# A change to a kernel

A Trainium2 kernel in raw Bass. Each change is traced through the code before it is run; then its result is given, and at the end why.

## The inputs

From the reference program:

~~~python
kernel_name = 'mk_decoder_postln_d2_seqx_r8_d99d10'
~~~

The reference program's inputs, by name, type and shape:

~~~text
x: float32 [64, 128, 128]
ctx_1024: float32 [64, 77, 128]
fside_BxSxS2_0: float32 [64, 128, 77]
mask_BxSxS2_ik1: int32 [64, 128, 77]
L0_attn_fw_Win: float32 [128, 512]
L0_attn_fw_convw: float32 [256, 4]
L0_attn_fw_convb: float32 [256]
L0_attn_fw_Wx: float32 [256, 40]
L0_attn_fw_Wdt: float32 [8, 256]
L0_attn_fw_bdt: float32 [256]
L0_attn_fw_Alog: float32 [256, 16]
L0_attn_fw_D: float32 [256]
L0_attn_fw_Wout: float32 [256, 128]
L0_attn_bw_Win: float32 [128, 512]
L0_attn_bw_convw: float32 [256, 4]
L0_attn_bw_convb: float32 [256]
L0_attn_bw_Wx: float32 [256, 40]
L0_attn_bw_Wdt: float32 [8, 256]
L0_attn_bw_bdt: float32 [256]
L0_attn_bw_Alog: float32 [256, 16]
L0_attn_bw_D: float32 [256]
L0_attn_bw_Wout: float32 [256, 128]
L0_attn_fwn_w: float32 [128]
L0_attn_fwn_b: float32 [128]
L0_attn_fin_w: float32 [128]
L0_attn_fin_b: float32 [128]
L0_attn_ff_W1: float32 [128, 256]
L0_attn_ff_b1: float32 [256]
L0_attn_ff_W2: float32 [256, 128]
L0_attn_ff_b2: float32 [128]
L0_xattn_wq_k: float32 [128, 128]
L0_xattn_wq_b: float32 [128]
L0_xattn_wk_k: float32 [128, 128]
L0_xattn_wk_b: float32 [128]
L0_xattn_wv_k: float32 [128, 128]
L0_xattn_wv_b: float32 [128]
L0_xattn_wo_k: float32 [128, 128]
L0_xattn_wo_b: float32 [128]
L0_ffn_ln1_g: float32 [128]
L0_ffn_ln1_b: float32 [128]
L0_ffn_ln2_g: float32 [128]
L0_ffn_ln2_b: float32 [128]
L0_ffn_wq: float32 [128, 128]
L0_ffn_bq: float32 [128]
L0_ffn_wk: float32 [128, 128]
L0_ffn_bk: float32 [128]
L0_ffn_wv: float32 [128, 128]
L0_ffn_bv: float32 [128]
L0_ffn_wo: float32 [128, 128]
L0_ffn_bo: float32 [128]
L0_ffn_gate_w: float32 [128, 8]
L0_ffn_gate_b: float32 [8]
L0_ffn_w1: float32 [8, 128, 512]
L0_ffn_b1: float32 [8, 512]
L0_ffn_w2: float32 [8, 512, 128]
L0_ffn_b2: float32 [8, 128]
L1_attn_Wq: float32 [128, 128]
L1_attn_Wk: float32 [128, 128]
L1_attn_Wv: float32 [128, 128]
L1_attn_Wo: float32 [128, 128]
L1_attn_qn_w: float32 [8]
L1_attn_kn_w: float32 [8]
L1_xattn_wq_w: float32 [128, 128]
L1_xattn_wq_b: float32 [128]
L1_xattn_wk_w: float32 [128, 128]
L1_xattn_wk_b: float32 [128]
L1_xattn_wv_w: float32 [128, 128]
L1_xattn_wv_b: float32 [128]
L1_xattn_wo_w: float32 [128, 128]
L1_xattn_wo_b: float32 [128]
L1_ffn_clip_x: float32 [1]
L1_ffn_clip_down: float32 [1]
L1_ffn_w_gate: float32 [352, 128]
L1_ffn_w_up: float32 [352, 128]
L1_ffn_w_down: float32 [128, 352]
~~~

## The kernel

This version passes the check below. Parts that the changes do not touch are left out, as marked.

~~~python
from contextlib import ExitStack
import numpy as np
import concourse.bass as bass
from concourse import mybir
F32 = mybir.dt.float32
BF16 = mybir.dt.bfloat16
I32 = mybir.dt.int32
ALU = mybir.AluOpType
ACT = mybir.ActivationFunctionType
AX = mybir.AxisListType
P = 128
B, S, D = 64, 128, 128
S2 = 77
H, DH = 16, 8
GB = 4
NG = B // GB
# ... lines 17 to 20 left out
        self.sem, self.per = sem, per
    def at(self, t, j=0):
        v = t * self.per + j
        return max(v, 0) if isinstance(v, int) else v
class Chain:
    def __init__(self, sem):
        self.sem, self.base, self.n = sem, 0, 0
# ... lines 28 to 46 left out
    chain.start(base + chain.n)
    tail(eng, chain)
def attention(nc, const, banks, tag, x_in, x_out, wq, wk, wv, wo, scale, bq=None, bk=None, bv=None, bo=None,
              ctx=None, mask=None, gate=None, ln=None, rms=None, normed=True):
    sk = S if ctx is None else S2
    kt = GB * sk
    PARTS, ROWS = 3, 6 * DH
    K_TIMES = (3, 2, 1)
    VC, VT = 16, 32
    VW = H // 2 * VC
    TURNS = NG // 2
# ... lines 58 to 73 stand in the diff
    nu = {u: n for n, u in enumerate(uses)}
# ... lines 75 to 80 stand in the diff
        def sem(name, per=1):
            return Count(nc.alloc_semaphore(f"{tag}_{name}"), per)
        dram_q = nc.dram_tensor(f"{tag}_q_parts", (2, PARTS, P, GT), BF16, kind="Internal").ap()
        dram_k = nc.dram_tensor(f"{tag}_k_parts", (2, sum(K_TIMES), P, kt), BF16, kind="Internal").ap()
        w = sb("w", [P, 4, D])
        bqk = sb("bqk", [P, 2])
        bvb = sb("bvb", [P, D])
        bor = sb("bor", [1, D])
        lnw = sb("lnw", [P, 2, D])
        xp = sb("xp", [P, 2, GB, D])
        xr = sb("xr", [P, 2, GB, D])
        cx = sb("cx", [P, GB, D]) if ctx is not None else None
        mi = sb("mi", [P, GB, S2], I32) if mask is not None else None
        neg = sb("neg", [P, 2, GB, S2]) if mask is not None else None
        gp = sb("gp", [P, 2, GB, S2]) if gate is not None else None
        xn = sb("xn", [P, GB, D]) if ln is not None else None
        xT = sb("xT", [P, GT])
        cT = sb("cT", [P, kt]) if ctx is not None else xT
        qf = sb("qf", [P, 2, GT])
        qr = sb("qr", [P, 2, GT])
        qp = sb("qp", [P, 2, PARTS, GT], BF16)
        qtok = sb("qtok", [P, 2, GB, D]) if rms else None
        sq = sb("sq", [P, 2, GB * D]) if rms else None
        ms = sb("ms", [P, 3, 2, GB * H]) if rms else None
        eps = sb("eps", [P, 1]) if rms else None
        Qs = sb("Qs", [P, 2, H, GT], BF16)
        Ks = sb("Ks", [P, 2, H, kt], BF16)
        vS = sb("vS", [P, 2, GB, D])
        vB = sb("vB", [P, 2, H, VT])
        sm = sb("sm", [P, 2, H, S2]) if mask is not None else None
        den = sb("den", [P, 8, H]) if gate is not None else None
        nm = sb("nm", [P, 2, 3, H])
        nmp = sb("nmp", [P, 2, PARTS, H], BF16)
        nmT = sb("nmT", [P, 2, S], BF16)
        pT = sb("pT", [P, 2, H, S])
        ou = sb("ou", [P, 2, S])
        rden = sb("rden", [P, H])
        on = sb("on", [P, D])
        oT = sb("oT", [P, S])
        r = sb("r", [P, 2, D])
        stat = sb("stat", [P, 2, 8])
        var = sb("var", [P, 2, 2])
        lst = sb("lst", [P, GB, 8]) if ln is not None else None
        lvar = sb("lvar", [P, 2, GB]) if ln is not None else None
        s_w = sem("weights"); s_setup = sem("setup"); s_zero = sem("zeroed"); s_xp = sem("x_loaded"); s_xr = [sem(f"residual_loaded{l}", 16) for l in range(2)]
        s_xpfree = sem("x_used"); s_pb = sem("proj_written", NU); s_pf = sem("proj_evacuated", NU)
        s_hi = sem("hi_ready", 2); s_r1 = sem("rest1_ready", 2)
        s_mid = sem("mid_ready", 2); s_lo = sem("lo_ready", 2)
        s_ps = sem("parts_stored", 16 * (PARTS + 1)); s_stk = sem("stack_loaded", 16 * (PARTS + 1))
        s_ln = sem("front_var", 1); s_lp = sem("front_pow", 1); s_xn = sem("front_norm", 1)
        s_neg = sem("neg_ready"); s_sq = sem("squares", 2); s_ms = sem("sums_of_squares", 2); s_rt = sem("roots"); s_qn = sem("qk_normed", 2)
        s_S = sem("scores", 4); s_Sf = sem("scores_used", 4); s_nmp = sem("max_parts"); s_T = sem("max_transposed")
        s_nmT = sem("max_rows"); s_st = sem("shifted", 4); s_e = sem("exp", 4)
        s_gp = [sem(f"gate_loaded{l}", 16) for l in range(2)]; s_tw = sem("weights_turned", 4); s_ev = sem("weights_copied", 4)
        s_mx = sem("row_maxima", 4) if mask is not None else None
        s_pg = sem("gated", 4); s_vb = sem("values_spread"); s_pv = sem("pv", 4); s_ou = sem("pv_evacuated")
        s_ot = sem("out_turned"); s_on = sem("out_normed"); s_o2 = sem("out_turned_back"); s_oT = sem("oT")
        s_y = sem("y"); s_r = sem("residual"); s_v = sem("var"); s_pw = sem("pow"); s_xo = sem("x_done") if normed else s_r
        s_store = sem("stored"); s_bq = sem("q_bias_scaled"); s_dve = nc.alloc_semaphore(f"{tag}_dve_done")
        s_pool = nc.alloc_semaphore(f"{tag}_pool_chain")
        s_step = nc.alloc_semaphore(f"{tag}_passed")
        s_use = s_st if gate is None else s_S
        bankS, bankT, bankO, bankP, bankM, bankY = banks[0:2], banks[2:4], banks[4], banks[5], banks[6], banks[7]
        bankMb = bankM.bitcast(BF16)
        NZ = 2 + (gate is None) + (sk < P)
        NW = sum(1 for t in (bq, bk, bv, bo) if t is not None) + 4 + (2 if ln is not None else 0) + (2 if rms else 0)
# ... lines 147 to 155 left out
        def _(sp):
# ... lines 157 to 164 left out
            if rms:
                for j, t in enumerate(rms):
# ... lines 167 to 171 left out
            if ln is not None:
                for j, t in enumerate(ln):
                    load_w(lnw[:, j, :], t.rearrange("(a d) -> a d", a=1).to_broadcast([P, D]))
            def load_x(g, par):
                sp.wait_ge(s_xpfree.sem, s_xpfree.at(g))
                sp.sem_inc(s_step, 1)
                sp.dma_start(xp[:, par], x_g[g]).then_inc(s_xp.sem, 16)
                if ctx is not None:
                    sp.dma_start(cx[0:S2], ctx.rearrange("(g b) t d -> g t b d", b=GB)[g]).then_inc(s_xp.sem, 16)
                if mask is not None:
                    sp.dma_start(mi[:], mask.rearrange("(g b) t d -> g t b d", b=GB)[g]).then_inc(s_xp.sem, 16)
            def load_gate(g, par):
                if gate is not None:
# ... lines 185 to 196 stand in the diff
                at = 0
# ... lines 198 to 203 stand in the diff
                for parts in K_TIMES:
                    fill(Qs[at * DH:(at + parts) * DH, par], dram_q[par, 0:parts])
                    at += parts
                fill(Ks[0:ROWS, par], dram_k[par])
            def residual(g, par):
                sp.wait_ge(s_store.sem, s_store.at((g - 1) * 16))
                sp.sem_inc(s_step, 1)
                sp.dma_start(xr[:, par], x_g[g]).then_inc(s_xr[par].sem, 16)
            def store(g, par):
                sp.wait_ge(s_xo.sem, s_xo.at((g + 1) * GB))
                sp.sem_inc(s_step, 1)
                sp.dma_start(o_g[g], xr[:, par]).then_inc(s_store.sem, 16)
# ... lines 216 to 234 stand in the diff
            turn(TURNS - 1, last=True)
            for l in range(2):
                store(NG - 2 + l, l)
            sp.wait_ge(s_store.sem, NG * 16)
        @block.tensor
        def _(pe):
            pe.wait_ge(s_w.sem, 16 * NW)
            def use(g, u):
                pe.wait_ge(s_pf.sem, s_pf.at(g, nu[u]))
            def done(ins):
                ins.then_inc(s_pb.sem, 1)
            def prep(u, g, par):
                use(g, u)
                if u == "x":
                    if ln is not None:
                        pe.wait_ge(s_xn.sem, s_xn.at(g + 1))
                    else:
                        pe.wait_ge(s_xp.sem, (g + 1) * 16 * LOADS)
                    for b in range(GB):
                        src = xn[:, b, :] if ln is not None else xp[:, par, b, :]
                        ins = pe.transpose(bankP[:, b * S:(b + 1) * S], src, ident[:])
                if u == "c":
                    for b in range(GB):
                        ins = pe.transpose(bankP[:, b * S2:(b + 1) * S2], cx[0:S2, b, :], ident[0:S2, 0:S2])
                if u == "q":
                    ins = pe.matmul(bankP[:], w[:, 0, :], xT[:], start=True, stop=True)
                if u == "k":
                    ins = pe.matmul(bankP[:, 0:kt], w[:, 1, :], cT[:], start=True, stop=True)
                if u in ("qt", "kt"):
                    for b in range(GB):
                        ins = pe.matmul(bankP[:, b * S:(b + 1) * S], xT[:, b * S:(b + 1) * S], w[:, 0 if u == "qt" else 1, :],
                                        start=True, stop=True)
                if u in ("qn", "kn"):
                    t = 0 if u == "qn" else 1
                    pe.wait_ge(s_qn.sem, s_qn.at(g, t + 1))
                    for b in range(GB):
                        ins = pe.transpose(bankP[:, b * S:(b + 1) * S], qtok[:, t, b, :], ident[:])
                if u == "v":
                    for b in range(GB):
                        ins = pe.matmul(bankP[0:sk, b * D:(b + 1) * D], cT[:, b * sk:(b + 1) * sk], w[:, 2, :],
                                        start=True, stop=True)
                done(ins)
            def scores(i, lb, c):
                b, l, q = 8 * i + lb, lb // GB, lb % GB
                if c == 0 and q == 0:
                    pe.wait_ge(s_stk.sem, s_stk.at(2 * i + l + 1))
                pe.wait_ge(s_Sf.sem, s_Sf.at(b, c + 1 - 2))
                for h in range(4):
                    hh = 4 * c + h
                    ins = pe.matmul(bankS[c % 2][:, h * sk:(h + 1) * sk], Qs[:, l, hh, q * S:(q + 1) * S],
                                    Ks[:, l, hh, q * sk:(q + 1) * sk], start=True, stop=True)
                ins.then_inc(s_S.sem, 1)
            def turn_max(b, lb):
                pe.wait_ge(s_nmp.sem, s_nmp.at(b + 1))
                pe.wait_ge(s_r.sem, s_r.at(b - 3))
                pe.sem_inc(s_step, 1)
                pe.transpose(bankMb[0:PARTS * H, 0:S], nmp[:, lb % 2].rearrange("p a h -> p (a h)"),
                             identb[:]).then_inc(s_T.sem, 1)
            def shifted(b, lb, c):
                l, q = lb // GB, lb % GB
# ... lines 295 to 309 left out
            def values(b, lb, c):
# ... lines 311 to 313 left out
                if gate is not None:
# ... lines 315 to 332 left out
            def out(b):
                pe.wait_ge(s_oT.sem, s_oT.at(b + 1))
                pe.wait_ge(s_r.sem, s_r.at(b))
                if gate is None:
# ... lines 337 to 341 left out
            def step(i, lb, c, live):
# ... lines 343 to 345 left out
                if gate is not None:
                    if live(1):
                        turn_weights(b - 1, (lb - 1) % 8, c)
                elif c == 0:
                    if live(2):
                        shifted(b - 2, (lb - 2) % 8, 3)
                    if live(1):
                        turn_max(b - 1, (lb - 1) % 8)
                elif live(1):
                    shifted(b - 1, (lb - 1) % 8, c - 1)
                if live(2):
                    values(b - 2, (lb - 2) % 8, c)
                if c == 1 and live(3):
                    turn_out(b - 3)
                if c == out_at and live(4):
                    out(b - 4)
# ... lines 362 to 378 stand in the diff
                turn(i)
            turn(TURNS - 1, last=True)
            for k in range(TAIL):
                for c in range(4):
                    step(TURNS, k, c, lambda n: k < n)
        @block.scalar
        def _(act):
            act.wait_ge(s_w.sem, 16 * NW)
            if rms or bq is not None:
                act.activation(bqk[:, 0:1], bqk[:, 0:1], ACT.Copy, scale=scale).then_inc(s_bq.sem, 1)
                act.wait_ge(s_bq.sem, 1)
# ... lines 390 to 392 left out
            def prep(u, g, par):
                if u == "x":
                    evac(g, "x", xT[:], bankP[:])
                if u == "c":
                    evac(g, "c", cT[:], bankP[:, 0:kt])
                if u in ("qt", "kt"):
                    t = 0 if u == "qt" else 1
                    act.wait_ge(s_pb.sem, s_pb.at(g, nu[u] + 1))
                    act.wait_ge(s_ms.sem, s_ms.at(g - 1, t + 1))
                    act.activation(sq[:, t, :], bankP[:], ACT.Square).then_inc(s_sq.sem, 1)
                    act.wait_ge(s_pf.sem, s_pf.at(g - 1, nu["qn" if t == 0 else "kn"] + 1))
                    evac(g, u, qtok[:, t].rearrange("p b d -> p (b d)"), bankP[:])
                if u in ("q", "k", "qn", "kn"):
                    t = 0 if u[0] == "q" else 1
                    n, bias = ((GT, bq), (kt, bk))[t]
                    act.wait_ge(s_lo.sem, s_lo.at(g - 1, t + 1))
                    k = {"scale": scale} if t == 0 else {}
                    if rms:
                        k = {"scale": bqk[:, t:t + 1]}
                    elif bias is not None:
                        k["bias"] = bqk[:, t:t + 1]
                    evac(g, u, qf[:, t, 0:n], bankP[:, 0:n], **k)
            def root(g):
                act.wait_ge(s_ms.sem, s_ms.at(g + 1))
                act.wait_ge(s_qn.sem, s_qn.at(g))
                act.activation(ms[:, 1], ms[:, 0], ACT.Sqrt, scale=1.0 / DH, bias=eps[:]).then_inc(s_rt.sem, 1)
# ... lines 419 to 431 left out
            def step(i, lb, c, live):
# ... lines 433 to 437 left out
                if gate is not None:
                    if c == 0 and live(1):
                        exp_rows(b - 1, (lb - 1) % 8, 3)
                    if c > 0 and live(0):
                        exp_rows(b, lb, c - 1)
                else:
                    if c == 0 and live(2):
                        exp(b - 2, (lb - 2) % 8, 3)
                    if c > 0 and live(1):
                        exp(b - 1, (lb - 1) % 8, c - 1)
                if c == 0 and live(4):
                    act.wait_ge(s_o2.sem, s_o2.at(b - 4 + 1))
# ... lines 450 to 473 stand in the diff
            turn(TURNS - 1, last=True)
            for k in range(TAIL):
                for c in range(4):
                    step(TURNS, k, c, lambda n: k < n)
        @block.vector
        def _(dve):
            dve.memset(Ks[:], 0.0).then_inc(s_zero.sem, 1)
            if gate is None:
                dve.memset(nmT[:], 0.0).then_inc(s_zero.sem, 1)
            if sk < P:
                dve.memset(pT[:], 0.0).then_inc(s_zero.sem, 1)
# ... lines 485 to 516 left out
            def squares(v, ch, g, t):
                v.wait_ge(s_sq.sem, s_sq.at(g, t + 1))
                v.wait_ge(s_rt.sem, s_rt.at(g))
                v.tensor_reduce(ms[:, 0, t, :].rearrange("p (b h) -> p b h", h=H),
                                sq[:, t, :].rearrange("p (b d h) -> p b h d", d=DH, h=H), AX.X, ALU.add).then_inc(s_ms.sem, 1)
            def rms_norm(v, ch, g):
                v.wait_ge(s_rt.sem, s_rt.at(g + 1))
                v.reciprocal(ms[:, 2], ms[:, 1]).then_inc(ch.sem, 1)
                v.wait_ge(ch.sem, ch.next())
                for t in range(2):
                    v.wait_ge(s_pf.sem, s_pf.at(g, nu["qt" if t == 0 else "kt"] + 1))
                    q4 = qtok[:, t].rearrange("p b (d h) -> p b d h", d=DH)
                    v.tensor_tensor(q4, q4, ms[:, 2, t, :].rearrange("p (b h) -> p b h", h=H).unsqueeze(2).to_broadcast([P, GB, DH, H]), ALU.mult).then_inc(s_qn.sem, 1)
            def high(v, ch, g, t):
                n = (GT, kt)[t]
                v.wait_ge(s_ps.sem, s_ps.at(g))
                v.wait_ge(s_pf.sem, s_pf.at(g, nu[(Q, K)[t]] + 1))
                v.tensor_copy(qp[:, t, 0, 0:n], qf[:, t, 0:n]).then_inc(s_hi.sem, 1)
            def middle(v, ch, g, t):
                n = (GT, kt)[t]
# ... lines 537 to 544 left out
                else:
                    ins = v.tensor_copy(vS[0:sk, par], src)
                ins.then_inc(s_pf.sem, 1)
            work = [(slot["v"] + later["v"], value_rows), (part_slot[0] + later["high"], lambda v, ch, g, par: high(v, ch, g, 0)),
                    (part_slot[1] + later["high"], lambda v, ch, g, par: high(v, ch, g, 1)),
                    (part_slot[0] + later["middle"], lambda v, ch, g, par: middle(v, ch, g, 0)),
                    (part_slot[1] + later["middle"], lambda v, ch, g, par: middle(v, ch, g, 1))]
            if ln is not None:
                work += [(norm_at[0], front_stats), (norm_at[1], front_norm)]
            if mask is not None:
                work += [(1, masks)]
# ... lines 556 to 562 stand in the diff
                v.wait_ge(s_S.sem, s_S.at(b, c + 1))
                if c == 0 and gate is None:
                    v.wait_ge(s_T.sem, s_T.at(b - 1))
                src = bankS[c % 2][:, 0:4 * sk].rearrange("p (h k) -> p h k", h=4)
                if mask is not None:
                    hs = slice(4 * c, 4 * c + 4)
                    if c == 0:
                        v.wait_ge(s_tw.sem, s_tw.at(b - 1))
                    v.tensor_tensor(sm[:, p, hs, :], src, neg[:, l, q, :].unsqueeze(1).to_broadcast([P, 4, S2]),
                                    ALU.add).then_inc(s_Sf.sem, 1)
                    v.wait_ge(s_Sf.sem, s_Sf.at(b, c + 1))
# ... lines 574 to 586 left out
            def maxima_rows(v, ch, b, lm):
                v.wait_ge(s_T.sem, s_T.at(b + 1))
                v.wait_ge(s_st.sem, s_st.at(b - 1))
                v.tensor_copy(nmT[0:PARTS * H, lm % 2, :], bankMb[0:PARTS * H, 0:S]).then_inc(s_nmT.sem, 1)
# ... lines 591 to 594 left out
            def weighted(v, ch, b, lm):
# ... lines 596 to 598 left out
                if gate is not None:
                    v.wait_ge(s_e.sem, s_e.at(b + 1))
                v.reciprocal(rden[:], o[:, :, DH] if gate is None else den[:, lm, :].rearrange("p (a u j) -> p a j u", a=2, u=2)).then_inc(ch.sem, 1)
                v.wait_ge(ch.sem, ch.next())
                v.tensor_tensor(heads(on[:]), o[:, :, 0:DH], rden[:].unsqueeze(2).to_broadcast([P, H, DH]),
# ... lines 604 to 622 left out
            def norm(v, ch, b, lm):
# ... lines 624 to 626 left out
            def step(v, ch, i, lb, c, live):
                b = 8 * i + lb
                if live(0):
                    maximum(v, ch, b, lb, c)
                    if c == 3 and gate is None:
                        split_maxima(v, ch, b, lb)
                if c == 0 and live(1) and gate is None:
                    maxima_rows(v, ch, b - 1, (lb - 1) % 8)
                if gate is not None:
                    if c == 0 and live(2):
                        weights_copied(v, ch, b - 2, (lb - 2) % 8, 3)
                    if c > 0 and live(1):
                        weights_copied(v, ch, b - 1, (lb - 1) % 8, c - 1)
                if c == 1 and normed and live(5):
                    norm(v, ch, b - 5, (lb - 5) % 8)
                if c == 2 and live(3):
                    weighted(v, ch, b - 3, (lb - 3) % 8)
# ... lines 644 to 660 stand in the diff
                        step(v, ch, TURNS, k, c, lambda n: k < n)
            of_seq = (4 if gate is None else 1) + (2 if normed else 0)
            of_group = (4 if ln is not None else 0) + (1 if rms else 0)
            looped(dve, s_dve, TURNS, 8 * of_seq + 2 * of_group, prologue, turn, tail)
        @block.gpsimd
        def _(pool):
            ins = pool.memset(vB[:], 0.0)
            ins.then_inc(s_pool, 1)
            pool.wait_ge(s_pool, 1)
            n = 1
            if gate is None:
                for p in range(2):
                    for half in range(2):
                        for u in range(2):
                            pool.memset(columns(vB[:, p], half, u, DH, 1), 1.0).then_inc(s_pool, 1)
                            n += 1
            if rms:
# ... lines 678 to 683 left out
            def front(g):
                if ln is not None:
# ... lines 686 to 688 left out
                else:
                    pool.wait_ge(s_pb.sem, s_pb.at(g, nu[turned] + 1))
                    if mask is not None:
                        pool.wait_ge(s_neg.sem, s_neg.at(g + 1))
                    pool.sem_inc(s_xpfree.sem, 1)
            def rest1(g, t):
                n = (GT, kt)[t]
                pool.wait_ge(s_hi.sem, s_hi.at(g, t + 1))
                pool.wait_ge(s_lo.sem, s_lo.at(g - 1, t + 1))
                pool.tensor_tensor(qr[:, t, 0:n], qf[:, t, 0:n], qp[:, t, 0, 0:n], ALU.subtract).then_inc(s_r1.sem, 1)
            def low(g, t):
                n = (GT, kt)[t]
                pool.wait_ge(s_mid.sem, s_mid.at(g, t + 1))
                pool.wait_ge(s_ps.sem, s_ps.at(g))
                pool.wait_ge(s_r1.sem, s_r1.at(g, t + 1))
                pool.tensor_tensor(qp[:, t, 2, 0:n], qr[:, t, 0:n], qp[:, t, 1, 0:n], ALU.subtract).then_inc(s_lo.sem, 1)
            turned = "c" if ctx is not None else "x"
            work = [(norm_at[0] + 1 if ln is not None else slot[turned] + 1, front),
                    (part_slot[0] + later["high"], lambda g: rest1(g, 0)), (part_slot[1] + later["high"], lambda g: rest1(g, 1)),
                    (part_slot[0] + later["middle"], lambda g: low(g, 0)), (part_slot[1] + later["middle"], lambda g: low(g, 1))]
            work.sort(key=lambda z: z[0])
            def spread(i, b, lm):
                l, q, p = lm // GB, lm % GB, lm % 2
                if q == 0:
                    g = 2 * i + l
                    pool.wait_ge(s_pf.sem, s_pf.at(g, nu["v"] + 1))
                pool.wait_ge(s_pv.sem, s_pv.at(b - 1))
                pool.sem_inc(s_step, 1)
                src = vS[0:sk, l, q, :].rearrange("p (a j u d) -> p a u j d", a=2, u=2, d=DH)
                for half in range(2):
                    for u in range(2):
                        ins = pool.tensor_copy(columns(vB[0:sk, p], half, u, 0, DH), src[:, half, u])
# ... lines 721 to 727 left out
            def step(i, lb, c, live):
                b = 8 * i + lb
                if gate is not None:
                    if c < 2 and live(1):
                        gated(b - 1, (lb - 1) % 8, c + 2, None)
                    if c >= 2 and live(0):
                        gated(b, lb, c - 2, (i + 1) * 16)
                if c == 1 and live(1):
                    spread(i if lb else i - 1, b - 1, (lb - 1) % 8)
                if c == 0 and normed and live(5):
                    lm = (lb - 5) % 8
                    pool.wait_ge(s_v.sem, s_v.at(b - 5 + 1))
                    pool.wait_ge(s_xo.sem, s_xo.at(b - 5 - 1))
                    pool.tensor_tensor(var[:, lm % 2, 1:2], var[:, lm % 2, 0:1], half_pow[:, 0:1], ALU.pow).then_inc(s_pw.sem, 1)
            def turn(i, first=False, last=False):
# ... lines 743 to 754 stand in the diff
            turn(TURNS - 1, last=True)
            for k in range(TAIL):
                for c in range(4):
                    step(TURNS, k, c, lambda n: k < n)
def experts(nc, const, banks, x, x1, y, a):
    E, F = 8, 512
    FT = F // P
    TURNS = NG // 2
    LOADS = 4
    TILES = B * S // P
    SORTED = TILES + E
# ... lines 766 to 771 left out
    with ExitStack() as st:
        def sb(name, shape, dt=F32):
            return st.enter_context(nc.sbuf_tensor(f"moe_{name}", shape, dt))
        def sem(name, per=1):
            return Count(nc.alloc_semaphore(f"moe_{name}"), per)
# ... lines 777 to 795 left out
        nv = sb("norm", [P, 2, 2, GB])
# ... lines 797 to 901 left out
        def _(pe):
            pe.wait_ge(s_set.sem, 1)
            pe.wait_ge(s_wf.sem, 16 * NWF)
            def front(g, l):
# ... lines 906 to 918 left out
            front(0, 0)
            front(1, 1)
            logits(0, 0)
            def turn_front(i):
                for l in range(2):
                    front(2 * i + l, l)
# ... lines 925 to 966 left out
            def turn(i, last=False):
                for l in range(2):
                    q = 2 * i + l
                    for j in range(GB):
                        if j + 1 < GB:
                            mids(q, l, j + 1)
                        elif not (last and l):
# ... lines 974 to 984 left out
        def _(act):
# ... lines 986 to 989 left out
            def front(g, l):
# ... lines 991 to 1025 left out
            front(0, 0)
            front(1, 1)
            copied(0, 0)
            with act.Fori(1, TURNS) as i:
                for l in range(2):
                    front(2 * i + l, l)
# ... lines 1032 to 1052 left out
        def _(dve):
# ... lines 1054 to 1068 left out
            def front(i, l):
# ... lines 1070 to 1172 left out
            for l in range(2):
                front(0, l)
            with dve.Fori(1, TURNS) as i:
                for l in range(2):
                    front(i, l)
# ... lines 1178 to 1197 left out
        def _(pool):
# ... lines 1199 to 1208 left out
            then(pool.affine_select(out=below[:], in_=below[:], compare_op=ALU.is_gt, fill=0.0, base=0,
# ... lines 1210 to 1265 left out
def mamba(nc, const, banks, x, y, a):
# ... lines 1267 to 1333 left out
    with ExitStack() as st:
        def sb(name, shape, dt=F32):
            return st.enter_context(nc.sbuf_tensor(f"m_{name}", shape, dt))
        def sem(name, per=1):
            return Count(nc.alloc_semaphore(f"m_{name}"), per)
# ... lines 1339 to 1386 left out
        s_u = sem("u"); s_tz = [sem(f"tanh_gate{c}") for c in range(NC)]; s_sz = sem("gate", 2); s_xd = sem("xd")
# ... lines 1388 to 1480 left out
        def _(pe):
# ... lines 1482 to 1562 left out
            def unit(g, l, d):
                n = 2 * g + d
                begins = not (isinstance(g, int) and n == 0)
                for k in range(SL):
# ... lines 1567 to 1570 left out
                    elif begins:
# ... lines 1572 to 1589 left out
        def _(act):
# ... lines 1591 to 1603 left out
            def prep(at, n, d, what):
# ... lines 1605 to 1662 left out
            def forward(at, g, l, what):
# ... lines 1664 to 1676 left out
                elif what == "f":
# ... lines 1678 to 1690 left out
            def work(at, what, g, l, d):
                if what == "o":
                    output(at, g if d else g - 1, 1 - d)
                elif what == "o_norm":
                    normed(nrm[:, 1 - d], nrm[:, 1 - d], 0, 2 * g + d - 1).then_inc(s_nrm.sem, 1)
                elif what in FF or what[:2] == "f_":
                    forward(at, g - 1, 1 - l, what)
                else:
                    prep(at, 2 * g + d + 1, 1 - d, what)
            def unit(g, l, d):
                for k in range(SL):
                    decay(2 * g + d, d, k)
                    for what in side(ACT_AT, g, d, k):
                        work(lambda name: use(g, d, name), what, g, l, d)
# ... lines 1705 to 1708 left out
            for what in ("xT", "c1", "c0", "z0", "z1", "xd", "move", "dt0", "dt1", "exp", "log"):
                prep(use_first, 0, 0, what)
            schedule(turn)(act)
            for d, names in ((0, ("o", "o_norm", "yT", "m0", "m1")), (1, ("f", "f_norm", "f_out"))):
                for what in names:
                    work(lambda name: use(NG, d, name), what, NG, 0, d)
        @block.vector
        def _(dve):
            def prep(v, ch, at, n, d, what):
                if what == "u":
                    v.wait_ge(s_cc.sem, s_cc.at(n + 1))
                    v.wait_ge(s_pf[6].sem, s_pf[6].at(at("c1")[1] + 1))
                    v.wait_ge(s_pf[7].sem, s_pf[7].at(at("c0")[1] + 1))
                    v.wait_ge(s_yd.sem, s_yd.at(n - 1))
                    v.scalar_tensor_tensor(u[:, d], tu[:], 1.0, cc[:], ALU.add, ALU.mult).then_inc(s_u.sem, 1)
                if what in ("z0", "z1"):
                    c = int(what[1])
                    k, m = at(what)
                    v.wait_ge(s_tz[c].sem, s_tz[c].at(n + 1))
                    v.wait_ge(s_yz.sem, s_yz.at(n - 1))
                    v.scalar_tensor_tensor(sz[:, d, c, :], tz[:, c, :], 1.0, banks[k], ALU.add, ALU.mult).then_inc(ch.sem, 1)
                    v.wait_ge(ch.sem, ch.next())
                    v.sem_inc(s_pf[k].sem, 1)
                    v.sem_inc(s_sz.sem, 1)
                if what == "split":
                    v.wait_ge(s_xd.sem, s_xd.at(n + 1))
                    v.wait_ge(s_Csh.sem, s_Csh.at(n))
                    v.wait_ge(s_C.sem, s_C.at(n - 1))
                    c = slice(CROW, CROW + NS)
                    v.tensor_copy(ch_hi[c, :], xd[c, :]).then_inc(s_hi.sem, 1)
                    v.wait_ge(s_hi.sem, s_hi.at(n + 1))
                    v.tensor_tensor(ch_r[c, :], xd[c, :], ch_hi[c, :], ALU.subtract).then_inc(ch.sem, 1)
                    v.wait_ge(ch.sem, ch.next())
                    v.tensor_copy(ch_mid[c, :], ch_r[c, :]).then_inc(s_mid.sem, 1)
                    v.wait_ge(s_mid.sem, s_mid.at(n + 1))
                    v.tensor_tensor(Cs[c, d, :], ch_r[c, :], ch_mid[c, :], ALU.subtract).then_inc(s_Cs.sem, 1)
                if what == "e":
                    v.wait_ge(s_w1.sem, s_w1.at(n + 1))
                    v.scalar_tensor_tensor(cc[:], tu[:], 1.0, cc[:], ALU.subtract, ALU.subtract).then_inc(s_e.sem, 1)
                if what == "dtu":
                    v.wait_ge(s_dr.sem, s_dr.at(n + 1))
                    v.wait_ge(s_dB.sem, s_dB.at(n - 1))
                    v.tensor_tensor(dtu[:, d], dt[:, d], u[:, d], ALU.mult).then_inc(s_dtu.sem, 1)
# ... lines 1752 to 1797 left out
            def prologue(v, ch):
# ... lines 1799 to 1809 left out
                for what in ("u", "z0", "z1", "split", "e", "dtu"):
                    prep(v, ch, use_first, 0, 0, what)
            def work(v, ch, at, what, i, g, l, d):
                if what in LAST:
                    post(v, ch, at, 2 * g + d - 1, g if d else g - 1, 1 - d, what)
                elif what[:2] == "f_":
                    forward(v, ch, at, g - 1, 1 - l, what, i if l else i - 1)
                else:
                    prep(v, ch, at, 2 * g + d + 1, 1 - d, what)
            def unit(v, ch, i, g, l, d):
                n = 2 * g + d
                for k in range(SL):
# ... lines 1822 to 1824 left out
                    elif not (isinstance(g, int) and n == 0):
                        times_C(v, n - 1, SL - 1)
                    for what in side(DVE_AT, g, d, k):
                        work(v, ch, lambda name: use(g, d, name), what, i, g, l, d)
# ... lines 1829 to 1832 left out
            def tail(v, ch):
                times_C(v, 2 * NG - 1, SL - 1)
                for d, names in ((0, ("y", "o_stats")), (1, ("f_stats", "f_affine"))):
                    for what in names:
                        work(v, ch, lambda name: use(NG, d, name), what, TURNS, NG, 0, d)
# ... lines 1838 to 1840 left out
        def _(pool):
# ... lines 1842 to 1851 left out
            then(pool.affine_select(out=flip[:], in_=flip[:], compare_op=ALU.not_equal, fill=1.0, base=-(P - 1),
                                    pattern=[[1, P]], channel_multiplier=1))
            then(pool.memset(selC[:], 0.0))
            for part in range(3):
                then(pool.affine_select(out=selC[:], in_=selC[:], compare_op=ALU.not_equal, fill=1.0, base=-32 * part,
# ... lines 1857 to 1860 left out
            def prep(n, d, what):
                if what == "dt":
                    pool.wait_ge(s_ln.sem, s_ln.at(n + 1))
                    pool.wait_ge(s_dA.sem, s_dA.at(n - 1))
                    pool.tensor_tensor(tu[:], tu[:], cc[:], ALU.subtract).then_inc(s_d1.sem, 1)
                    pool.wait_ge(s_d1.sem, s_d1.at(n + 1))
                    pool.tensor_tensor(dt[:, d], tu[:], tz[:], ALU.add).then_inc(s_dr.sem, 1)
                if what == "far":
                    pool.wait_ge(s_dtu.sem, s_dtu.at(n + 1))
                    pool.sem_inc(s_step, 1)
                    pool.memset(dt[:, d].rearrange("p c (b t) -> p (c b) t", t=S)[:, :, 0:1], FAR).then_inc(s_dt.sem, 1)
# ... lines 1872 to 1886 left out
            def work(what, g, d):
# ... lines 1888 to 1890 left out
                elif what == "o_pow":
                    power(0, n - 1)
                elif what == "f_pow":
                    power(1, g - 1)
                elif what == "out_pow":
                    power(2, g - 1)
                else:
                    prep(n + 1, 1 - d, what)
            def unit(g, d):
                for k in range(SL):
                    inputs(2 * g + d, g, d, k)
                    for what in side(POOL_AT, g, d, k):
                        work(what, g, d)
# ... lines 1904 to 1907 left out
            for what in ("dt", "far"):
                prep(0, 0, what)
            schedule(turn)(pool)
            for d, names in ((0, ("gated", "o_pow")), (1, ("f_pow", "out_pow"))):
                for what in names:
                    work(what, NG, d)
def quantized(nc, const, banks, x, y, a):
    I = 352
    IC = 3
# ... lines 1917 to 1922 left out
    with ExitStack() as st:
        def sb(name, shape, dt=F32):
            return st.enter_context(nc.sbuf_tensor(f"q_{name}", shape, dt))
        def sem(name, per=1):
            return Count(nc.alloc_semaphore(f"q_{name}"), per)
# ... lines 1928 to 1945 left out
        kt = sb("kt", [P, IC])
# ... lines 1947 to 2001 left out
        def _(pe):
# ... lines 2003 to 2019 left out
            def turned(g):
# ... lines 2021 to 2032 left out
            def turn(i, last=False):
                for l in range(2):
                    g = 2 * i + l
                    gate_up(g, l)
                    if not (last and l):
                        turned(g + 1)
            turned(0)
# ... lines 2040 to 2061 left out
        def _(act):
# ... lines 2063 to 2078 left out
            def tanh(g):
                for c in range(IC):
                    act.wait_ge(s_gu.sem, s_gu.at(g, c + 1))
                    act.wait_ge(s_h.sem, s_h.at(g - 1, c + 1))
                    act.activation(th[:, c, :], banks[2 + 2 * c], ACT.Tanh, scale=kt[:, c:c + 1]).then_inc(s_th.sem, 1)
# ... lines 2084 to 2119 left out
        def _(dve):
# ... lines 2121 to 2140 left out
            def prologue(v, ch):
# ... lines 2142 to 2170 left out
                v.tensor_scalar(kt[:], wscale[:, 0:IC], scl[:, 0:1], 0.5, ALU.mult, ALU.mult).then_inc(ch.sem, 1)
# ... lines 2172 to 2174 left out
                v.tensor_tensor(kk[:], kk[:], kt[:], ALU.mult).then_inc(s_k.sem, 1)
# ... lines 2176 to 2264 left out
def constants(nc, st, banks):
# ... lines 2266 to 2271 left out
    with nc.Block() as block:
        @block.gpsimd
        def _(pool):
# ... lines 2275 to 2280 left out
            pool.affine_select(out=ident[:], in_=ident[:], compare_op=ALU.not_equal, fill=1.0, base=0,
                               pattern=[[-1, P]], channel_multiplier=1).then_inc(s, 1)
            pool.affine_select(out=identb[:], in_=identb[:], compare_op=ALU.not_equal, fill=1.0, base=0,
                               pattern=[[-1, P]], channel_multiplier=1).then_inc(s, 1)
            for part in range(3):
                pool.affine_select(out=sel[:], in_=sel[:], compare_op=ALU.not_equal, fill=1.0, base=-part * H,
# ... lines 2287 to 2289 left out
def build(nc, a, out, stages="MXFNYQ"):
# ... lines 2291 to 2295 left out
    def cross0(x, y):
        attention(nc, const, banks, "x0", x, y, *of("L0_xattn_", "wq_k", "wk_k", "wv_k", "wo_k"), root8,
                  *of("L0_xattn_", "wq_b", "wk_b", "wv_b", "wo_b"), ctx=a["ctx_1024"], mask=a["mask_BxSxS2_ik1"],
                  gate=a["fside_BxSxS2_0"])
    def front_attention(x, y):
        attention(nc, const, banks, "f0", x, y, *of("L0_ffn_", "wq", "wk", "wv", "wo"), root8,
                  *of("L0_ffn_", "bq", "bk", "bv", "bo"), ln=of("L0_ffn_", "ln1_g", "ln1_b"), normed=False)
    def attention1(x, y):
        attention(nc, const, banks, "a1", x, y, *of("L1_attn_", "Wq", "Wk", "Wv", "Wo"), DH ** -0.5,
                  rms=of("L1_attn_", "qn_w", "kn_w"))
# ... lines 2306 to 2334 left out
def kernel(**inputs):
# ... lines 2336 to 2339 left out
    for name, value in inputs.items():
# ... lines 2341 to 2345 left out
        if name in BY_WIDTH:
            v = v.reshape(-1, H, DH)[:, HEADS].swapaxes(1, 2).reshape(v.shape)
# ... lines 2348 to 2357 left out
~~~

## The check

Each version is built for the chip and then run in the instruction-level simulator with its race detector on. The run must end, and the outputs must be finite and agree with the reference within bounds. A version can fail by a data race, a semaphore race, a deadlock, NaN or inf, wrong values, a read of memory that it has not written, or a refusal by the build. The simulator fills memory that was never written with NaN and refuses most reads of bytes that still belong to an earlier tile.

## Change 1, to the kernel above

~~~diff
--- before.py
+++ after.py
@@ -58,16 +58,14 @@
     TAIL = 6
     ident, identb, ones_row, sel = const["ident"], const["identb"], const["ones_row"], const["sel"]
     half_pow = const["half_pow"]
-    norm_at = (0, 1)
+    norm_at = (-8, -7)
     if rms:
-        slot = {"x": 0, "qt": 1, "kt": 2, "v": 3, "qn": 5, "kn": 6}
-        later = {"v": 0, "high": 0, "middle": 1, "squares": 0, "root": 0, "norm": 1}
+        slot = {"x": -8, "qt": -7, "kt": -6, "qn": -3, "kn": -2, "v": 3}
+        later = {"v": 1, "high": 0, "middle": 1, "squares": 0, "root": 1, "norm": 2}
     elif ln is not None:
-        slot, later = {"x": 3, "q": 4, "k": 5, "v": 7}, {"v": 6, "high": 1, "middle": 2}
-    elif gate is not None:
-        slot, later = {"x": 2, "c": 5, "q": 4, "k": 6, "v": 7}, {"v": 5, "high": 1, "middle": 2}
+        slot, later = {"x": -5, "q": -4, "k": -3, "v": 3}, {"v": 3, "high": 1, "middle": 2}
     else:
-        slot, later = {"x": 2, "c": 5, "q": 4, "k": 6, "v": 7}, {"v": 3, "high": 1, "middle": 3}
+        slot, later = {"x": -7, "q": -5, "c": -4, "k": -3, "v": 3}, {"v": 3, "high": 1, "middle": 2}
     out_at = 3 if ctx is None else 2
     uses = sorted(slot, key=lambda u: slot[u])
     NU = len(uses)
@@ -75,6 +73,9 @@
     Q, K = ("qn", "kn") if rms else ("q", "k")
     part_slot = (slot[Q], slot[K])
     LOADS = 1 + (ctx is not None) + (mask is not None)
+    def due(z, now, i, l, last):
+        g = 2 * i + l + (1 if z >= 0 else 2)
+        return now == z % 16 and not (last and g >= NG), g, (1 - l if z >= 0 else l)
     with ExitStack() as st:
         def sb(name, shape, dt=F32):
             return st.enter_context(nc.sbuf_tensor(f"{tag}_{name}", shape, dt))
@@ -185,12 +186,9 @@
                     sp.wait_ge(s_pg.sem, s_pg.at((g - 1) * GB))
                     sp.sem_inc(s_step, 1)
                     sp.dma_start(gp[:, par], gate.rearrange("(g b) t d -> g t b d", b=GB)[g]).then_inc(s_gp[par].sem, 16)
-            def stack(g, par):
+            def save_parts(g, par):
                 def save(dst, src):
                     sp.dma_start(dst.rearrange("a p t -> p a t"), src).then_inc(s_ps.sem, 16)
-                def fill(stack_rows, parts):
-                    sp.dma_start(stack_rows.rearrange("p h t -> p (h t)"),
-                                 parts.rearrange("a (d h) t -> (a d) (h t)", d=DH)).then_inc(s_stk.sem, 16)
                 sp.wait_ge(s_lo.sem, s_lo.at(g, 1))
                 save(dram_q[par], qp[:, 0])
                 sp.wait_ge(s_lo.sem, s_lo.at(g, 2))
@@ -198,6 +196,10 @@
                 for part, times in enumerate(K_TIMES):
                     save(dram_k[par, at:at + times], qp[:, 1, part:part + 1, 0:kt].to_broadcast([P, times, kt]))
                     at += times
+            def fill_stack(g, par):
+                def fill(stack_rows, parts):
+                    sp.dma_start(stack_rows.rearrange("p h t -> p (h t)"),
+                                 parts.rearrange("a (d h) t -> (a d) (h t)", d=DH)).then_inc(s_stk.sem, 16)
                 sp.wait_ge(s_ps.sem, s_ps.at(g + 1))
                 sp.wait_ge(s_use.sem, s_use.at((g - 1) * GB))
                 at = 0
@@ -216,19 +218,22 @@
             def turn(i, first=False, last=False):
                 for l in range(2):
                     g = 2 * i + l
+                    if not last:
+                        load_x(g + 2, l)
+                    if not (last and l):
+                        save_parts(g + 1, 1 - l)
                     if not first:
                         store(g - 2, l)
+                    if not (last and l):
+                        load_gate(g + 1, 1 - l)
+                        fill_stack(g + 1, 1 - l)
                     residual(g, l)
-                    if not (last and l):
-                        stack(g + 1, 1 - l)
-                        load_gate(g + 1, 1 - l)
-                    if not last:
-                        load_x(g + 2, l)
             load_x(0, 0)
+            load_x(1, 1)
+            load_gate(0, 0)
+            save_parts(0, 0)
             sp.wait_ge(s_zero.sem, NZ)
-            stack(0, 0)
-            load_gate(0, 0)
-            load_x(1, 1)
+            fill_stack(0, 0)
             turn(0, first=True)
             with sp.Fori(1, TURNS - 1) as i:
                 turn(i)
@@ -362,17 +367,19 @@
                 if c == 3 and live(3):
                     turn_back(b - 3)
             def slots(i, lb, c, last):
-                l, z = lb // GB, 4 * (lb % GB) + c
                 for u in uses:
-                    if z == slot[u] and not (last and l):
-                        prep(u, 2 * i + l + 1, 1 - l)
+                    now, g, par = due(slot[u], 4 * (lb % GB) + c, i, lb // GB, last)
+                    if now:
+                        prep(u, g, par)
             def turn(i, first=False, last=False):
                 for lb in range(8):
                     for c in range(4):
                         step(i, lb, c, lambda k: not (first and lb < k))
                         slots(i, lb, c, last)
-            for u in uses:
-                prep(u, 0, 0)
+            for g in range(2):
+                for u in uses:
+                    if g == 0 or slot[u] < 0:
+                        prep(u, g, g)
             pe.wait_ge(s_zero.sem, NZ)
             turn(0, first=True)
             with pe.Fori(1, TURNS - 1) as i:
@@ -450,24 +457,25 @@
                     act.wait_ge(s_y.sem, s_y.at(b - 4))
                     act.activation(oT[:], bankY[:, 0:S], ACT.Copy).then_inc(s_oT.sem, 1)
             def slots(i, lb, c, last):
-                l, z = lb // GB, 4 * (lb % GB) + c
-                if last and l:
-                    return
                 for u in uses:
-                    if u != "v" and z == slot[u]:
-                        prep(u, 2 * i + l + 1, 1 - l)
-                if rms and z == slot["v"] + later["root"]:
-                    root(2 * i + l + 1)
+                    now, g, par = due(slot[u], 4 * (lb % GB) + c, i, lb // GB, last)
+                    if u != "v" and now:
+                        prep(u, g, par)
+                if rms:
+                    now, g, par = due(slot["kt"] + later["root"], 4 * (lb % GB) + c, i, lb // GB, last)
+                    if now:
+                        root(g)
             def turn(i, first=False, last=False):
                 for lb in range(8):
                     for c in range(4):
                         step(i, lb, c, lambda k: not (first and lb < k))
                         slots(i, lb, c, last)
-            for u in uses:
-                if rms and u == "qn":
-                    root(0)
-                if u != "v":
-                    prep(u, 0, 0)
+            for g in range(2):
+                for u in uses:
+                    if rms and u == "qn":
+                        root(g)
+                    if u != "v" and (g == 0 or slot[u] < 0):
+                        prep(u, g, g)
             turn(0, first=True)
             with act.Fori(1, TURNS - 1) as i:
                 turn(i)
@@ -556,7 +564,7 @@
             if rms:
                 work += [(slot["qt"] + later["squares"], lambda v, ch, g, par: squares(v, ch, g, 0)),
                          (slot["kt"] + later["squares"], lambda v, ch, g, par: squares(v, ch, g, 1)),
-                         (slot["v"] + later["norm"], lambda v, ch, g, par: rms_norm(v, ch, g))]
+                         (slot["kt"] + later["norm"], lambda v, ch, g, par: rms_norm(v, ch, g))]
             work.sort(key=lambda z: z[0])
             def maximum(v, ch, b, lb, c):
                 l, q, p = lb // GB, lb % GB, lb % 2
@@ -644,17 +652,19 @@
                 if c == 3 and live(4):
                     add_residual(v, ch, b - 4, (lb - 4) % 8, (i + (lb - 4) // 8 + 1) * 16)
             def prologue(v, ch):
-                for z, f in work:
-                    f(v, ch, 0, 0)
+                for g in range(2):
+                    for z, f in work:
+                        if g == 0 or z < 0:
+                            f(v, ch, g, g)
             def turn(v, ch, i):
                 first, last = isinstance(i, int) and i == 0, isinstance(i, int) and i == TURNS - 1
                 for lb in range(8):
                     for c in range(4):
                         step(v, ch, i, lb, c, lambda k: not (first and lb < k))
-                        l = lb // GB
                         for z, f in work:
-                            if z == 4 * (lb % GB) + c and not (last and l):
-                                f(v, ch, 2 * i + l + 1, 1 - l)
+                            now, g, par = due(z, 4 * (lb % GB) + c, i, lb // GB, last)
+                            if now:
+                                f(v, ch, g, par)
             def tail(v, ch):
                 for k in range(TAIL):
                     for c in range(4):
@@ -743,12 +753,14 @@
                 for lb in range(8):
                     for c in range(4):
                         step(i, lb, c, lambda k: not (first and lb < k))
-                        l = lb // GB
                         for z, f in work:
-                            if z == 4 * (lb % GB) + c and not (last and l):
-                                f(2 * i + l + 1)
-            for z, f in work:
-                f(0)
+                            now, g, par = due(z, 4 * (lb % GB) + c, i, lb // GB, last)
+                            if now:
+                                f(g)
+            for g in range(2):
+                for z, f in work:
+                    if g == 0 or z < 0:
+                        f(g)
             turn(0, first=True)
             with pool.Fori(1, TURNS - 1) as i:
                 turn(i)
~~~

### Trace

**Step 1. The diff, hunk by hunk.**
- Constants: `norm_at` becomes negative and `slot` partly negative; `later` changes too. The gated case now takes the final `else`: x -7, q -5, c -4, k -3, v 3, `later` v 3, high 1, middle 2.
- `due` maps z to position `z % 16`. z >= 0 serves group G+1, z < 0 serves group G+2.
- SP: `stack` splits into `save_parts` (`s_lo`, `s_ps`, `dram_q/k`) and `fill_stack` (`s_ps`, `s_use`, `s_stk`, `Qs/Ks`). The turn and prologue orders change.
- PE, ACT: slots go through `due`, and the prologue does group 0 fully plus the negative slots of group 1. `root` hangs on `kt`.
- DVE: `rms_norm` hangs on `kt`. Prologue and turn go through `due`.
- Pool: the same for `front`, `rest1`, `low`.

**Step 2. `due` bounds.** Turn i=0: l=0 gives groups 1 (z>=0) and 2 (z<0); l=1 gives 2 and 3. Middle, i=3: l=0 gives 7 and 8; l=1 gives 8 and 9. Last, i=7, NG=16: l=0, z>=0 gives 15; l=0, z<0 gives 16, skipped; l=1 gives 16 and 17, skipped. The prologue handles all of group 0 and the negative part of group 1. Each item runs once per group, and parity is g mod 2 in both arms.

**Step 3. Bank P order, `else` case.** `uses` is x, q, c, k, v. In group G, v(G+1) is at position 3 and its DVE evacuation at 6. x(G+2) is at 9, q at 11, c at 12, k at 13. Does x(G+2) overwrite `xT` or `cT` before v(G+1) has read it? `pe.wait_ge(s_pf.sem, s_pf.at(g, nu[u]))` for x demands the five evacuations of the earlier group, v included, so no.

**Step 4. RMS case.** `uses` is x, qt, kt, qn, kn, v at -8, -7, -6, -3, -2, 3. Squares are at -7 and -6, root at -5, norm at -4, high at -3 and -2, middle at -2 and -1. In the prologue ACT calls `root(g)` before "qn" for g = 0 and 1, after qt and kt; `squares(1, .)` waits `s_rt.at(1)`, which `root(0)` supplies. No cycle is seen here.

**Step 5. SP order.** `high(1)` in the DVE prologue waits `s_ps.at(1)`; SP reaches `save_parts(0, 0)` only after `load_x(1, 1)`, which waits `s_xpfree.at(1)`. Outside the LayerNorm call that count comes from pool's `front(0)`. So `front(0)` must be reachable without help from group 1 or from later work. Without a mask or LayerNorm it waits only for PE's transpose, `s_pb.at(0, nu[turned] + 1)`, which closes. With a mask there is one more wait, followed next.

**Step 6. Masked attention ("x0", which has ctx, mask and gate).** Pool `front`:
`if mask is not None: pool.wait_ge(s_neg.sem, s_neg.at(g + 1))`.
Its place is `slot[turned] + 1` = -4 + 1 = -3. The DVE entry is unchanged: `work += [(1, masks)]`, z = 1. The body of `masks` is left out; "neg_ready" and the `neg` buffer tie `s_neg` to it. Formerly masks at 1 came before front at 5 + 1 = 6. Now front at -3 sorts before masks at 1. Does DVE need pool between those places?

**Step 7. Both lists for group 0, sorted.**
- Pool: -4 `rest1(0,0)`; -3 `front(0)`, then `low(0,0)` (stable sort, front listed first); -2 `rest1(0,1)`; -1 `low(0,1)`.
- DVE: -4 high q; -3 middle q; -2 high k; -1 middle k; 1 masks; 6 value rows.

Run by hand:
- DVE high q raises `s_hi` to 1, pool `rest1(0,0)` raises `s_r1` to 1, and DVE middle q goes on.
- Pool then stands in `front(0)` on `s_neg` >= 1.
- DVE does high k: `s_ps.at(0)` = 0, and `s_pf` for k is available because ACT's k evacuation waits, beside PE's k projection, only `s_lo.at(-1, 2)` = 0. `s_hi` becomes 2.
- DVE comes to middle k. It splits the remainder `qr[:, 1]`, which pool's `rest1(0, 1)` writes with `then_inc(s_r1.sem, 1)`.

The lines of `middle` that hold its wait are left out. The data flow leaves little choice: `low` computes `qr - qp[:, t, 1]` after `s_mid`, so `qp[:, t, 1]` must be the rounded `qr`. DVE and pool are separate instruction streams that synchronise only through semaphores. A wait on `s_r1` >= 2 is therefore what a race-free passing version needs there.

**Step 8. The cycle.** Pool `front(0)` waits for `masks(0)`. `masks(0)` stands behind DVE middle k. Middle k waits for `rest1(0,1)`, which stands behind `front(0)`. Can reordering free it? Pool and DVE queues are in order, and a wait holds what follows it. Can another party raise `s_neg`? No printed line does. SP cannot help either: `mi` for group 0 was loaded by `load_x(0, 0)`, and SP now waits at `s_xpfree` >= 1 for `load_x(1, 1)`. ACT and PE soon stop on dependent waits.

**Step 9. Would a later trip have the same trouble?** In steady state `front(G+2)` is at position 13 of group G, `masks(G+2)` at position 1 of group G+1, and middle k(G+2) at position 15 of group G lies between them. The same cycle would recur, so this is not a prologue accident.

**Step 10. Remaining places.** LayerNorm: `front_stats` -8, `front_norm` -7, pool front -7, x -5; pool's front precedes no missing mask, since mask is None there. DRAM parts: `save_parts(g+1)` overwrites what `fill_stack(g-1)` read. The parts of g+1 are finished late in group g-1, after DVE's maxima waited `s_S`, behind PE's `s_stk` wait for that fill; this closes. `fill_stack` still waits `s_ps.at(g + 1)` and `s_use`. Old and new operand shapes agree.

**Step 11. Weighing.** The masked call should stop in its prologue on every schedule, with pool at `s_neg` and DVE at the k middle part. The inferred links are the unprinted wait in `middle` and that `masks` raises `s_neg`; were that wait absent, a read of `qr` not ordered after its write would fail instead. No other fault was found ahead of this. The forecast is a hang.

Verdict before the run: it deadlocks (chance of passing: 4 in 100).

### Result

The version deadlocked.

~~~text
DeadlockException: Deadlock detected!
simulate(): machine quiescent with 7 timeline(s) still parked — deadlock:
  Core 0: DVE waits for PL, PL waits for DVE.
  The program has branches, so an instruction said to be still to come may never run.
  Core 0: DVE is stuck at I-13172 (TensorCopy, kernel.py:546): x0_rest1_ready (Sem111) is 1 and must be >= 2. PL I-14675 (TensorTensor, kernel.py:708) would add 1, but comes 4 instructions after I-14668, where PL is stuck; 10 more instructions would add to it.
  Core 0: PL is stuck at I-14668 (EventSemaphore, just before kernel.py:714): x0_neg_ready (Sem119) is 0 and must be >= 1. DVE I-13175 (TensorScalarPtr, kernel.py:524) would add 1, but comes 2 instructions after I-13172, where DVE is stuck; 5 more instructions would add to it.
  Core 0: ACT is stuck at I-12233 (Activation, kernel.py:399): x0_proj_written (Sem108) is 5 and must be >= 6. PE I-10078 (Matmult, kernel.py:260) would add 1, but comes 4 instructions after I-10074, where PE is stuck; 24 more instructions would add to it.
  Core 0: SP is stuck at I-9813 (EventSemaphore, just before kernel.py:179): x0_x_used (Sem107) is 0 and must be >= 1. PL I-14668 (EventSemaphore, just before kernel.py:714) would add 1, but PL is stuck at it; 5 more instructions would add to it.
  Core 0: PE is stuck at I-10074 (EventSemaphore, just before kernel.py:260): x0_proj_evacuated (Sem109) is 4 and must be >= 5. DVE I-13178 (TensorTensor, kernel.py:552) would add 1, but comes 4 instructions after I-13172, where DVE is stuck; 25 more instructions would add to it.
~~~

## Trying a fix

Steps 6 to 8 found this cycle. DVE I-13172 waits for `x0_rest1_ready` 2 (it is 1), pool I-14668 in `front` for `x0_neg_ready` 1 (it is 0). A repair can put pool's masked `front` behind `masks`; moving `masks` to a negative place instead would approach `neg` rows still in use.

~~~diff
--- before.py
+++ after.py
@@ -714,5 +714,5 @@
                 pool.tensor_tensor(qp[:, t, 2, 0:n], qr[:, t, 0:n], qp[:, t, 1, 0:n], ALU.subtract).then_inc(s_lo.sem, 1)
             turned = "c" if ctx is not None else "x"
-            work = [(norm_at[0] + 1 if ln is not None else slot[turned] + 1, front),
+            work = [(norm_at[0] + 1 if ln is not None else 2 if mask is not None else slot[turned] + 1, front),
                     (part_slot[0] + later["high"], lambda g: rest1(g, 0)), (part_slot[1] + later["high"], lambda g: rest1(g, 1)),
                     (part_slot[0] + later["middle"], lambda g: low(g, 0)), (part_slot[1] + later["middle"], lambda g: low(g, 1))]
~~~

At place 2, `front(0)` follows both `rest1` and `low` calls, and `front(G+1)` follows `masks(G+1)` at place 1. `load_x(G+2)` then starts early in group G, before PE's x at position 9. It also puts SP's next `fill_stack` behind scores of group G, so its `s_stk` increments follow PE's wait. The left-out waits in `masks` and the unmasked calls, which this run never reached, remain the risk. Chance of passing: 75 in 100.

The patched version failed with a semaphore race.

~~~text
SemaphoreRace: SP (I-15424) increments semaphore 115:f0_stack_loaded from 64 to 80 and is not ordered after PE (I-15625)'s wait for it >= 64, which can be met by SP (I-15409) (incremented it to 16), SP (I-15410) (incremented it to 32), SP (I-15411) (incremented it to 48), SP (I-15412) (incremented it to 64) and also by SP (I-15410) (incremented it to 32), SP (I-15411) (incremented it to 48), SP (I-15412) (incremented it to 64) and this update: on hardware the wait may pass after either.
~~~

### A second try, on top of the first

The first cause was right and its patch held for that fault: the x0 deadlock is gone, and a race it hid shows in "f0". There `fill_stack(0, 0)` gives `f0_stack_loaded` its 64, by SP I-15409 to I-15412, and PE I-15625 waits for 64. I-15424 is the first fill of `fill_stack(1, 1)`. With g = 1 its `s_use.at((g - 1) * GB)` is 0, so it follows neither PE's wait nor the landing of group 0's fills, and its 16 can stand in for one of them. The change set this off: `-3` for k lets the prologue make group 1's parts, so `s_lo` no longer holds SP until group 0's scores run. The masked call gets that order from `load_x`. A wait on `s_stk.at(g)` before the fills supplies it for every call and group.

~~~diff
--- before.py
+++ after.py
@@ -203,4 +203,5 @@
                 sp.wait_ge(s_ps.sem, s_ps.at(g + 1))
                 sp.wait_ge(s_use.sem, s_use.at((g - 1) * GB))
+                sp.wait_ge(s_stk.sem, s_stk.at(g))
                 at = 0
                 for parts in K_TIMES:
~~~

`s_stk.at(g)` is 64g, exactly what groups 0 to g-1 add. Later increments therefore follow all that PE's wait counts, which makes them safe. SP waits only for its own issued DMAs, whose sources are already complete, so no cycle arises, and g = 0 asks for 0. `s_ps` has such an order already, from `fill_stack`'s own wait. The remaining risk is a hidden fault in the RMS call or in left-out waits written for the old places. Chance of passing: 73 in 100.

The patched version passed the check.

The run bears out both patches in the simulator; it was not run on a chip. The wait cures the race. It gives up only the overlap of `fill_stack(0, 0)` with `fill_stack(1, 1)`: later, PE has already waited for the earlier fill. "The masked call gets that order from `load_x`" fails in the last turn, where `if not last:` skips that load; there `store(g - 2, l)` gives it, through `norm` behind scores.

## Why change 1 failed

The code gives the rule: each stream stops at its wait, so two waits whose increments each lie behind the other never end. Before the change masks at 1 preceded `front` at 6, and on DVE also middle k at 8, so masks stood behind no wait on `rest1` of the same group's k, at 7.

A chip would hang too, since its engines keep separate instruction streams synchronised only by semaphores.

The second rule: for a wait for at least a count, an increment it did not count but that can stand in for a counted one must be ordered after the wait or after the increments it counted. Formerly k of group 1 was made at 5 or later of group 0, behind maxima that need its scores, and so behind PE's wait.

The trace in hindsight. The forecast of a hang was right; steps 6 to 8 decided it. Step 7 inferred the wait in `middle` from data flow because its lines were left out; the message settles that it is there, and that `masks` raises `s_neg`.

Step 10 missed the second fault. Its "behind PE's `s_stk` wait for that fill; this closes" does not hold for group 0: both parities add to one `s_stk`, so that wait could be met partly by the second group's fill. The first try's run showed this race in `f0`, and the patched version passed with `s_stk.at(g)` awaited before each group's fills. Step 9's recurrence in later trips was not run.

To carry over. When a software pipeline's work items are moved to earlier slots, re-sort every engine's list and check each wait between them, such as `front` on `s_neg`, against the item that did not move (`masks`) and the items now between them. Then check each shared count, such as `s_stk`, for an order that the old slots supplied.
